# Layer-norm work moved half a block earlier in the attention projection, and the starting increments of stage semaphores issued from other engines

A Trainium2 kernel in raw Bass, reviewed for correctness before it was run.

## The reference

~~~python
import numpy as np
import jax
import jax.numpy as jnp
def _softmax(x, axis=-1):
    return jax.nn.softmax(x, axis=axis)
def _gelu(x):
    return jax.nn.gelu(x, approximate=True)
def _silu(x):
    return jax.nn.silu(x)
def _sigmoid(x):
    return jax.nn.sigmoid(x)
def _layernorm(x, axis=-1, eps=1e-05):
    m = jnp.mean(x, axis=axis, keepdims=True)
    v = jnp.var(x, axis=axis, keepdims=True)
    return (x - m) / jnp.sqrt(v + eps)
def _scatter_add(tgt, idx, src, axis=0):
    return tgt.at[idx].add(src)
def _segment_sum(src, seg, n):
    return jax.ops.segment_sum(src, seg, n)
kernel_name = 'mk_hybrid_d1_jaxref_r4_6f4303'
def setup_inputs(seed: int=0):
    np.random.seed(seed)
    _w = jnp.asarray
    def _L0_attn_a_setup():
        import jax, jax.numpy as jnp
        import numpy as np
        B, S, DIM = (4, 1024, 256)
        ERR_CLIP = 5.0
        GRAD_CLIP = 1.0
        INIT_STD = 0.02
        def _silu_deriv(x):
            s = jax.nn.sigmoid(x)
            return s * (1.0 + x * (1.0 - s))
        def _forward(x, Wk, Wv, Wq, Wout, W0, W1, Wg_decay, bg_decay, Wg_lr, bg_lr, Wg_mom, bg_mom):
            k = x @ Wk.T
            v = x @ Wv.T
            q = x @ Wq.T
            alpha = jax.nn.sigmoid(jnp.mean(x @ Wg_decay.T + bg_decay))
            lr = jax.nn.sigmoid(jnp.mean(x @ Wg_lr.T + bg_lr))
            eta = jax.nn.sigmoid(jnp.mean(x @ Wg_mom.T + bg_mom))
            W0d = jax.lax.stop_gradient(W0)
            W1d = jax.lax.stop_gradient(W1)
            pre1 = k @ W0d.T
            a1 = jax.nn.silu(pre1)
            pred = a1 @ W1d.T
            scale = 2.0 / float(S)
            err = jnp.clip(pred - v, -ERR_CLIP, ERR_CLIP)
            d2 = scale * err
            g1 = jnp.clip(jnp.einsum('bsd,bse->de', d2, a1), -GRAD_CLIP, GRAD_CLIP)
            d1 = d2 @ W1d * _silu_deriv(pre1)
            g0 = jnp.clip(jnp.einsum('bsd,bse->de', d1, k), -GRAD_CLIP, GRAD_CLIP)
            m0 = eta * jnp.zeros_like(W0) - lr * g0
            m1 = eta * jnp.zeros_like(W1) - lr * g1
            W0n = (1.0 - alpha) * W0 + m0
            W1n = (1.0 - alpha) * W1 + m1
            h = jax.nn.silu(q @ W0n.T) @ W1n.T
            return h @ Wout.T
        key = jax.random.key(seed)
        ks = jax.random.split(key, 10)
        fan = 1.0 / np.sqrt(DIM)
        return {'x': jax.random.normal(ks[0], (B, S, DIM), jnp.float32), 'Wk': jax.random.normal(ks[1], (DIM, DIM), jnp.float32) * INIT_STD, 'Wv': jax.random.normal(ks[2], (DIM, DIM), jnp.float32) * INIT_STD, 'Wq': jax.random.normal(ks[3], (DIM, DIM), jnp.float32) * INIT_STD, 'Wout': jax.random.normal(ks[4], (DIM, DIM), jnp.float32) * INIT_STD, 'W0': jax.random.normal(ks[5], (DIM, DIM), jnp.float32) * fan, 'W1': jax.random.normal(ks[6], (DIM, DIM), jnp.float32) * fan, 'Wg_decay': jax.random.normal(ks[7], (1, DIM), jnp.float32) * INIT_STD, 'bg_decay': jnp.full((1,), -4.0, jnp.float32), 'Wg_lr': jax.random.normal(ks[8], (1, DIM), jnp.float32) * INIT_STD, 'bg_lr': jnp.zeros((1,), jnp.float32), 'Wg_mom': jax.random.normal(ks[9], (1, DIM), jnp.float32) * INIT_STD, 'bg_mom': jnp.zeros((1,), jnp.float32)}
    _L0_attn_a_in = _L0_attn_a_setup()
    def _L0_attn_b_setup():
        import math
        import jax, jax.numpy as jnp
        import numpy as np
        D_MODEL = 256
        N_HEADS = 16
        D_K = D_MODEL // N_HEADS
        D_C = 64
        B, S = (2, 512)
        key = jax.random.key(seed)
        ks = jax.random.split(key, 7)
        sd = lambda fan_in: 1.0 / math.sqrt(fan_in)
        return {'x': jax.random.normal(ks[0], (B, S, D_MODEL), dtype=jnp.float32), 'W_dq': jax.random.uniform(ks[1], (D_MODEL, D_C), minval=-sd(D_MODEL), maxval=sd(D_MODEL), dtype=jnp.float32), 'W_uq': jax.random.uniform(ks[2], (D_C, N_HEADS * D_K), minval=-sd(D_C), maxval=sd(D_C), dtype=jnp.float32), 'W_dkv': jax.random.uniform(ks[3], (D_MODEL, D_C), minval=-sd(D_MODEL), maxval=sd(D_MODEL), dtype=jnp.float32), 'W_uk': jax.random.uniform(ks[4], (D_C, N_HEADS * D_K), minval=-sd(D_C), maxval=sd(D_C), dtype=jnp.float32), 'W_uv': jax.random.uniform(ks[5], (D_C, N_HEADS * D_K), minval=-sd(D_C), maxval=sd(D_C), dtype=jnp.float32), 'W_o': jax.random.uniform(ks[6], (N_HEADS * D_K, D_MODEL), minval=-sd(N_HEADS * D_K), maxval=sd(N_HEADS * D_K), dtype=jnp.float32)}
    _L0_attn_b_in = _L0_attn_b_setup()
    def _L0_ffn_setup():
        import jax, jax.numpy as jnp
        import numpy as np
        TOPK = 8
        BN_EPS = 1e-05
        key = jax.random.key(seed)
        ks = jax.random.split(key, 5)
        b, n, d = (2, 256, 256)
        h, nk, kd = (8, 64, 128)
        ne = nk * nk
        scale = 0.02
        return {'inputs': jax.random.normal(ks[0], (b, n, d), jnp.float32), 'gamma': jnp.ones((d,), jnp.float32), 'beta': jnp.zeros((d,), jnp.float32), 'w_q': jax.random.normal(ks[1], (2 * h * kd, d), jnp.float32) * scale, 'keys': jax.random.normal(ks[2], (h, nk, 2, kd), jnp.float32) * scale, 'key_in': jax.random.normal(ks[3], (ne, d), jnp.float32) * scale, 'key_out': jax.random.normal(ks[4], (ne, d), jnp.float32) * scale}
    _L0_ffn_in = _L0_ffn_setup()
    _d = {'L0_attn_a_x': _L0_attn_a_in['x'], 'L0_attn_a_Wk': _L0_attn_a_in['Wk'], 'L0_attn_a_Wv': _L0_attn_a_in['Wv'], 'L0_attn_a_Wq': _L0_attn_a_in['Wq'], 'L0_attn_a_Wout': _L0_attn_a_in['Wout'], 'L0_attn_a_W0': _L0_attn_a_in['W0'], 'L0_attn_a_W1': _L0_attn_a_in['W1'], 'L0_attn_a_Wg_decay': _L0_attn_a_in['Wg_decay'], 'L0_attn_a_bg_decay': _L0_attn_a_in['bg_decay'], 'L0_attn_a_Wg_lr': _L0_attn_a_in['Wg_lr'], 'L0_attn_a_bg_lr': _L0_attn_a_in['bg_lr'], 'L0_attn_a_Wg_mom': _L0_attn_a_in['Wg_mom'], 'L0_attn_a_bg_mom': _L0_attn_a_in['bg_mom'], 'L0_attn_b_W_dq': _L0_attn_b_in['W_dq'], 'L0_attn_b_W_uq': _L0_attn_b_in['W_uq'], 'L0_attn_b_W_dkv': _L0_attn_b_in['W_dkv'], 'L0_attn_b_W_uk': _L0_attn_b_in['W_uk'], 'L0_attn_b_W_uv': _L0_attn_b_in['W_uv'], 'L0_attn_b_W_o': _L0_attn_b_in['W_o'], 'L0_ffn_gamma': _L0_ffn_in['gamma'], 'L0_ffn_beta': _L0_ffn_in['beta'], 'L0_ffn_w_q': _L0_ffn_in['w_q'], 'L0_ffn_keys': _L0_ffn_in['keys'], 'L0_ffn_key_in': _L0_ffn_in['key_in'], 'L0_ffn_key_out': _L0_ffn_in['key_out']}
    _x0 = _d['L0_attn_a_x']
    _d['L0_attn_a_x'] = jax.random.normal(jax.random.fold_in(jax.random.key(seed), 1), (2, 2048, 256), dtype=_x0.dtype)
    del _x0
    return _d
def reference(L0_attn_a_x, L0_attn_a_Wk, L0_attn_a_Wv, L0_attn_a_Wq, L0_attn_a_Wout, L0_attn_a_W0, L0_attn_a_W1, L0_attn_a_Wg_decay, L0_attn_a_bg_decay, L0_attn_a_Wg_lr, L0_attn_a_bg_lr, L0_attn_a_Wg_mom, L0_attn_a_bg_mom, L0_attn_b_W_dq, L0_attn_b_W_uq, L0_attn_b_W_dkv, L0_attn_b_W_uk, L0_attn_b_W_uv, L0_attn_b_W_o, L0_ffn_gamma, L0_ffn_beta, L0_ffn_w_q, L0_ffn_keys, L0_ffn_key_in, L0_ffn_key_out):
    def _L0_attn_a_ref(x, Wk, Wv, Wq, Wout, W0, W1, Wg_decay, bg_decay, Wg_lr, bg_lr, Wg_mom, bg_mom):
        import jax, jax.numpy as jnp
        import numpy as np
        B, S, DIM = (4, 1024, 256)
        ERR_CLIP = 5.0
        GRAD_CLIP = 1.0
        INIT_STD = 0.02
        def _silu_deriv(x):
            s = jax.nn.sigmoid(x)
            return s * (1.0 + x * (1.0 - s))
        def _forward(x, Wk, Wv, Wq, Wout, W0, W1, Wg_decay, bg_decay, Wg_lr, bg_lr, Wg_mom, bg_mom):
            k = x @ Wk.T
            v = x @ Wv.T
            q = x @ Wq.T
            alpha = jax.nn.sigmoid(jnp.mean(x @ Wg_decay.T + bg_decay))
            lr = jax.nn.sigmoid(jnp.mean(x @ Wg_lr.T + bg_lr))
            eta = jax.nn.sigmoid(jnp.mean(x @ Wg_mom.T + bg_mom))
            W0d = jax.lax.stop_gradient(W0)
            W1d = jax.lax.stop_gradient(W1)
            pre1 = k @ W0d.T
            a1 = jax.nn.silu(pre1)
            pred = a1 @ W1d.T
            scale = 2.0 / float(S)
            err = jnp.clip(pred - v, -ERR_CLIP, ERR_CLIP)
            d2 = scale * err
            g1 = jnp.clip(jnp.einsum('bsd,bse->de', d2, a1), -GRAD_CLIP, GRAD_CLIP)
            d1 = d2 @ W1d * _silu_deriv(pre1)
            g0 = jnp.clip(jnp.einsum('bsd,bse->de', d1, k), -GRAD_CLIP, GRAD_CLIP)
            m0 = eta * jnp.zeros_like(W0) - lr * g0
            m1 = eta * jnp.zeros_like(W1) - lr * g1
            W0n = (1.0 - alpha) * W0 + m0
            W1n = (1.0 - alpha) * W1 + m1
            h = jax.nn.silu(q @ W0n.T) @ W1n.T
            return h @ Wout.T
        return _forward(x, Wk, Wv, Wq, Wout, W0, W1, Wg_decay, bg_decay, Wg_lr, bg_lr, Wg_mom, bg_mom)
    def _L0_attn_b_ref(x, W_dq, W_uq, W_dkv, W_uk, W_uv, W_o):
        import math
        import jax, jax.numpy as jnp
        import numpy as np
        D_MODEL = 256
        N_HEADS = 16
        D_K = D_MODEL // N_HEADS
        D_C = 64
        B, S = (2, 512)
        Bx, Sx, _ = x.shape
        c_q = x @ W_dq
        Q = (c_q @ W_uq).reshape(Bx, Sx, N_HEADS, D_K)
        c_kv = x @ W_dkv
        K = (c_kv @ W_uk).reshape(Bx, Sx, N_HEADS, D_K)
        V = (c_kv @ W_uv).reshape(Bx, Sx, N_HEADS, D_K)
        scores = jnp.einsum('bqhd,bkhd->bhqk', Q, K) / math.sqrt(D_K)
        causal = jnp.tril(jnp.ones((Sx, Sx), dtype=bool))
        scores = jnp.where(causal, scores, -jnp.inf)
        attn = jax.nn.softmax(scores, axis=-1)
        out = jnp.einsum('bhqk,bkhd->bqhd', attn, V).reshape(Bx, Sx, N_HEADS * D_K)
        return out @ W_o
    def _L0_ffn_ref(inputs, gamma, beta, w_q, keys, key_in, key_out):
        import jax, jax.numpy as jnp
        import numpy as np
        TOPK = 8
        BN_EPS = 1e-05
        b, n, d = inputs.shape
        h, nk, _, kd = keys.shape
        k = TOPK
        x = inputs.reshape(b * n, d)
        mu = jnp.mean(x, axis=0)
        var = jnp.mean(jnp.square(x - mu), axis=0)
        xn = (x - mu) * jax.lax.rsqrt(var + BN_EPS) * gamma + beta
        q = (xn @ w_q.T).reshape(b, n, 2, h, kd).transpose(2, 0, 1, 3, 4)
        sim = jnp.einsum('pbnhd,hkpd->pbnhk', q, keys)
        s, i = jax.lax.top_k(sim, k)
        sx, sy = (s[0], s[1])
        ix, iy = (i[0], i[1])
        all_scores = (sx[..., :, None] + sy[..., None, :]).reshape(b, n, h, k * k)
        all_idx = (ix[..., :, None] * nk + iy[..., None, :]).reshape(b, n, h, k * k)
        scores, pk = jax.lax.top_k(all_scores, k)
        idx = jnp.take_along_axis(all_idx, pk, axis=-1)
        w_down = key_in[idx]
        w_up = key_out[idx]
        o = jnp.einsum('bnd,bnhkd->bnhk', inputs, w_down)
        o = jax.nn.gelu(o, approximate=False) * jax.nn.softmax(scores, axis=-1)
        return jnp.einsum('bnhk,bnhkd->bnd', o, w_up)
    x = L0_attn_a_x
    x = x + _L0_attn_a_ref(_layernorm(x, axis=-1), L0_attn_a_Wk, L0_attn_a_Wv, L0_attn_a_Wq, L0_attn_a_Wout, L0_attn_a_W0, L0_attn_a_W1, L0_attn_a_Wg_decay, L0_attn_a_bg_decay, L0_attn_a_Wg_lr, L0_attn_a_bg_lr, L0_attn_a_Wg_mom, L0_attn_a_bg_mom)
    x = x + _L0_ffn_ref(_layernorm(x, axis=-1), L0_ffn_gamma, L0_ffn_beta, L0_ffn_w_q, L0_ffn_keys, L0_ffn_key_in, L0_ffn_key_out)
    x = x + _L0_attn_b_ref(_layernorm(x, axis=-1), L0_attn_b_W_dq, L0_attn_b_W_uq, L0_attn_b_W_dkv, L0_attn_b_W_uk, L0_attn_b_W_uv, L0_attn_b_W_o)
    x = x + _L0_ffn_ref(_layernorm(x, axis=-1), L0_ffn_gamma, L0_ffn_beta, L0_ffn_w_q, L0_ffn_keys, L0_ffn_key_in, L0_ffn_key_out)
    return x
_drawn_inputs = setup_inputs
def setup_inputs(seed=0):
    import zlib
    import numpy as np
    out = dict(_drawn_inputs(seed))
    spreads = {'L0_ffn_gamma': (1.0, 0.6), 'L0_ffn_beta': (0.0, 0.8)}
    factors = {'L0_attn_a_Wg_decay': 200.0,
     'L0_attn_a_Wg_lr': 8.0,
     'L0_attn_b_W_dq': 8.0,
     'L0_attn_b_W_uq': 8.0,
     'L0_attn_b_W_dkv': 4.65,
     'L0_attn_b_W_uk': 8.0,
     'L0_attn_b_W_uv': 4.589,
     'L0_attn_b_W_o': 4.653,
     'L0_ffn_w_q': 8.0,
     'L0_ffn_keys': 8.0,
     'L0_ffn_key_in': 8.0,
     'L0_ffn_key_out': 8.0}
    for name, (base, spread) in spreads.items():
        noise = np.random.default_rng([zlib.crc32(name.encode()), seed]).standard_normal(out[name].shape)
        drawn = base * np.exp(spread * noise) if base else spread * noise
        out[name] = jnp.asarray(drawn.astype(out[name].dtype))
    for name, factor in factors.items():
        out[name] = (out[name] * factor).astype(out[name].dtype)
    return out
~~~

## The kernel before

This version passed the check below.

Parts that the change does not touch are left out, as marked.

~~~python
from contextlib import ExitStack
import concourse.bass as bass
from concourse import mybir
F32, F16, BF16 = mybir.dt.float32, mybir.dt.float16, mybir.dt.bfloat16
U16 = mybir.dt.uint16
ALU, ACT, AX = mybir.AluOpType, mybir.ActivationFunctionType, mybir.AxisListType
P = 128
D = 256
DH = D // P
BATCH, SEQ = 2, 2048
T = BATCH * SEQ
BLK = 512
BT = BLK // P
NBLK = T // BLK
CH = 256
NCH = T // CH
LN_EPS = 1e-5
ONE = 1
class Chain:
    def __init__(self, eng, sem, base=0):
        self.eng, self.sem, self.base, self.n = eng, sem, base, 0
    def mark(self, ins):
# ... lines 23 to 26 left out
    def link(self, ins):
        self.mark(ins)
        self.wait()
def newton_reciprocal(nc, chain, out, root, var_eps, tmp):
    chain.link(nc.vector.reciprocal(out, root))
    chain.link(nc.vector.tensor_tensor(tmp[:], out, out, ALU.mult))
# ... lines 33 to 35 left out
LNB = 4
LN_LINKS = LNB * (BT + BT + 5)
def layer_norm_pass(nc, sem, tag, x_dram, xt_dram, ident_dram, feature_stats=None, xln_dram=None,
                    prefetch=None, last_loads=None, last_root=None, last_statistics=None):
    with ExitStack() as ctx:
        def sb(name, shape, dt=F32):
            return ctx.enter_context(nc.sbuf_tensor(tag + name, shape, dt))
# ... lines 43 to 48 left out
        pxt = [ctx.enter_context(nc.psum_tensor(f"{tag}pxt{u}", [P, DH, BLK], F32)) for u in range(2)]
# ... lines 50 to 59 left out
        NK = BLK // CH
# ... lines 61 to 65 left out
        def two_before(eng, what, b, u):
            eng.wait_ge(what, ONE + (b - 1 if u >= 1 else b))
        @block.sync
        def _(sp):
# ... lines 70 to 89 left out
            for u in range(LNB):
                sp.wait_ge(xln_ready, ONE + NBLK - LNB + u + 1)
                stores(NBLK - LNB + u, u)
                if last_loads is not None and u == 0:
# ... lines 94 to 97 left out
            for u in range(2):
                sp.wait_ge(xt_stored[u], ONE + 16 * NBLK // 2 * NK)
                if xln_dram is not None:
                    sp.wait_ge(xln_stored[u], ONE + 16 * NBLK // 2)
        @block.tensor
        def _(pe):
# ... lines 104 to 114 left out
        def _(act):
            def root(b, u):
                act.wait_ge(var_ready, ONE + b + 1)
                nc.scalar.activation(rstd[:, u, :], var_eps[:, u, :], ACT.Sqrt).then_inc(root_ready, 1)
# ... lines 119 to 133 left out
        def _(dve):
            def statistics(b, u, chain):
                for t in range(BT):
                    chain.mark(nc.vector.bn_stats(ln_stats[:, u, t, :], xin[u][:, t, :]))
# ... lines 138 to 143 left out
            def deviations(b, u, chain):
                dve.wait_ge(root_ready, ONE + b + 1)
                chain.link(newton_reciprocal(nc, chain, rstd[:, u, :], rstd[:, u, :], var_eps[:, u, :], ln_tmp))
            def normalise(b, u, k):
                two_before(dve, xt_ready, b, u)
                if xln_dram is not None:
# ... lines 150 to 174 left out
            if last_statistics is not None:
                dve.wait_ge(counted, ONE + NBLK)
                last_statistics(dve)
NH, NK, KD, TOPK = 8, 64, 128, 8
NE = NK * NK
NSUB = 2 * NH * NK
HK = NH * TOPK
BN_EPS = 1e-5
NX = NE // P
PS, PAIR = 16, 2
NS = P // PS
NG = NX // 2
HR, WR = 2, 2
XT_AT, EXP_AT, TURN_AT = 0, 2, 6
SCORE_STEPS = 4
E_SCALE = 16.0
def identity_prepare(nc, sem, ident_dram):
    with ExitStack() as ctx:
        ident = ctx.enter_context(nc.sbuf_tensor("ip_ident", [P, P], F32))
# ... lines 194 to 196 left out
        def _(pool):
            nc.gpsimd.memset(ident[:], 0.0).then_inc(ident_zero, 1)
            pool.wait_ge(ident_zero, ONE + 1)
            nc.gpsimd.affine_select(out=ident[:], in_=ident[:], compare_op=ALU.not_equal, fill=1.0, base=0,
# ... lines 201 to 206 left out
def product_key_memory(nc, sem, tag, x_dram, y_dram, xt_dram, ident_dram, wct_dram, kin_dram, kout_dram, gamma, beta):
    with ExitStack() as ctx:
        def sb(name, shape, dt=F32):
            return ctx.enter_context(nc.sbuf_tensor(tag + name, shape, dt))
# ... lines 211 to 230 left out
        with ExitStack() as first:
            def fb(name, shape, dt=F32):
                return first.enter_context(nc.sbuf_tensor(tag + name, shape, dt))
# ... lines 234 to 265 left out
def routed_experts(nc, sem, tag, x_dram, y_dram, xt_dram, ident, xt_in, wct, kin_t, kout, scale, shift, consts_loaded,
                   xt_loaded, weights_loaded, kout_loaded, hidden):
    with ExitStack() as ctx:
        def sb(name, shape, dt=F32):
            return ctx.enter_context(nc.sbuf_tensor(tag + name, shape, dt))
        def pb(name, shape):
            return ctx.enter_context(nc.psum_tensor(tag + name, shape, F32))
# ... lines 273 to 320 left out
        PAIRS = ((0, 0), (0, 1), (1, 0))
# ... lines 322 to 335 left out
        def _(pool):
# ... lines 337 to 340 left out
            def split_xt(c, slot):
                pool.wait_ge(xt_copied, ONE + c + 1)
                nc.gpsimd.tensor_tensor(xt[slot][:, 1, :, :], xt_in[:], xt[slot][:, 0, :, :], ALU.subtract).then_inc(xt_lo_ready, 1)
            def split_weighted(c, slot, s):
                pool.wait_ge(hi_ready, ONE + c * NS + s + 1)
                if s + 2 < NS or s + 1 < NS and exists(c + 1):
                    pool.wait_ge(hot_ready, ONE + c * NS + s + 3)
                hi, lo = step_parts(slot, s)
                nc.gpsimd.tensor_tensor(lo, weighted[s % WR], hi, ALU.subtract).then_inc(lo_ready, 1)
            def one(c, slot):
                for s in range(NS):
# ... lines 352 to 382 left out
        def _(pe):
# ... lines 384 to 409 left out
            EXPERT_STEPS = 12
# ... lines 411 to 471 left out
        def _(act):
            def normalise(c):
                act.wait_ge(xt_loaded, ONE + c * 16 + 16)
                above(act, sim_ready, 2 * c)
# ... lines 476 to 496 left out
            def gelu(c, slot, g):
                act.wait_ge(hid_ready, ONE + c * NG + g + 1)
                above(act, out_read, (c - 2) * NG + g + 1 if not isinstance(c, int) or c > 1 else 0)
                nc.scalar.activation(hidden[slot][:, 2 * g:2 * g + 2, :], p_hid[g % 2][:], ACT.Gelu, scale=1.0 / E_SCALE).then_inc(gelu_ready, 1)
            def round_weighted(c, slot, s):
# ... lines 502 to 504 left out
            def one(c, slot):
                nxt = exists(c + 1)
                for s in range(NS):
                    if s == 0 and exists(c - 1):
                        gelu(c, slot, NG - 1)
                    if s and nxt:
                        gelu(c + 1, 1 - slot, 2 * s - 1)
                    if s == XT_AT and exists(c + 2):
                        normalise(c + 2)
                        copy_xt(c + 2, slot)
                    if s == EXP_AT and nxt:
                        exponent(c + 1)
                    if s and nxt:
                        gelu(c + 1, 1 - slot, 2 * s)
                    if s == TURN_AT and nxt:
                        copy_picks(c + 1, 1 - slot)
                    round_weighted(c, slot, s)
                    if s == 0 and nxt:
                        gelu(c + 1, 1 - slot, 0)
                    if exists(c + 2):
                        if s % SCORE_STEPS == SCORE_STEPS - 1:
                            copy_scores(c + 2, s // SCORE_STEPS)
            act.wait_ge(base_ready, ONE + 1)
            normalise(0)
            copy_xt(0, 0)
            copy_scores(0, 0)
            copy_scores(0, 1)
            for g in range(NG):
                gelu(0, 0, g)
                if g == NG // 2:
                    normalise(1)
                    copy_xt(1, 1)
            exponent(0)
# ... lines 538 to 542 left out
        def _(dve):
            PICK_STEPS = 13
# ... lines 545 to 646 left out
            def one(c, slot):
                chain = Chain(dve, steps, (c + 1) * PICK_STEPS)
                more = exists(c + 1)
                for s in range(NS):
                    weigh(c, slot, s)
                    if s == NS - 1 and exists(c - 1):
                        add_residual(c - 1)
                    if more:
# ... lines 655 to 700 left out
ERR_CLIP, GRAD_CLIP = 5.0, 1.0
ERR_SCALE = 2.0 / 1024.0
NT = T // P
def memory_prepare(nc, sem, ident_dram, Wk, Wv, Wout, W0, W1, w):
    with ExitStack() as ctx:
        def sb(name, shape, dt=F32):
            return ctx.enter_context(nc.sbuf_tensor(name, shape, dt))
# ... lines 708 to 712 left out
        pt = [ctx.enter_context(nc.psum_tensor(f"mp_pt{i}", [P, DH, D], F32)) for i in range(len(order))]
        pw = ctx.enter_context(nc.psum_tensor("mp_pw", [P, DH, D], F32))
        loaded = sem("mp_loaded")
        turned, copied, product = sem("mp_turned"), sem("mp_copied"), sem("mp_product")
        block = ctx.enter_context(nc.Block())
        @block.sync
        def _(sp):
            sp.dma_start(ident[:], ident_dram).then_inc(loaded, 16)
# ... lines 721 to 723 left out
        def _(pe):
            pe.wait_ge(loaded, ONE + 16 * (len(order) + 1))
            for i, name in enumerate(order):
                for a in range(DH):
# ... lines 728 to 744 left out
def memory_gradients(nc, sem, xln_dram, xt_dram, ident_dram, w, grad1, grad0t, experts):
    RING = 8
    w_q, keys, key_in, key_out, wct_dram, kin_dram, kout_dram = experts
    with ExitStack() as ctx:
        def sb(name, shape, dt=F32):
            return ctx.enter_context(nc.sbuf_tensor("mg_" + name, shape, dt))
        def ring(name, shape, n=RING, dt=F32):
            return [sb(f"{name}{i}", shape, dt) for i in range(n)]
        def pb(name):
            return ctx.enter_context(nc.psum_tensor("mg_" + name, [P, DH * P * 2], F32))
# ... lines 755 to 767 left out
        XG, SLOTS = 4, 4
# ... lines 769 to 777 left out
        N_KEYT, N_WCT, N_KIN, N_KOUT = NH // 4, 4, DH * NX // XG, NX // XG
        FIRST_KIN = N_KEYT + N_WCT
        N_PREP, KOUT_AT = FIRST_KIN + N_KIN, 3
        assert N_PREP <= NT and (N_KOUT - 1) * KOUT_AT + 1 < NT
        block = ctx.enter_context(nc.Block())
        def above(eng, what, value):
# ... lines 784 to 790 left out
        def kin_item(n):
            return (n - FIRST_KIN) if FIRST_KIN <= n < N_PREP else None
        def kout_item(n):
            return n // KOUT_AT if n % KOUT_AT == 0 and n // KOUT_AT < N_KOUT else None
        @block.sync
        def _(sp):
            sp.dma_start(ident[:], ident_dram).then_inc(ident_loaded, 16)
# ... lines 798 to 802 left out
            def load_kin(j):
                above(sp, prep_taken, FIRST_KIN + DH * (j - SLOTS + 1) if j >= SLOTS else 0)
                sp.dma_start(kin[j % SLOTS][:], key_in.rearrange("(x y) d -> y x d", y=P)[:, j * XG:(j + 1) * XG, :]).then_inc(
                    kin_loaded[j % SLOTS], 16)
# ... lines 807 to 825 left out
            for n in range(RING, NT + 3):
# ... lines 827 to 834 left out
                if kin_item(done) is not None:
                    store_kin(kin_item(done))
                    j = kin_item(done) // DH
                    if kin_item(done) % DH == DH - 1 and j + SLOTS < N_KIN // DH:
                        load_kin(j + SLOTS)
                if n < NT:
# ... lines 841 to 851 left out
        def _(pe):
            def prepare(n):
# ... lines 854 to 859 left out
                elif n < FIRST_KIN:
                    dh, side = (n - N_KEYT) // 2, (n - N_KEYT) % 2
                    for h in range(NH):
                        last = nc.tensor.matmul(p_prep[:, h * NK:(h + 1) * NK], wq[:, side * NH + h, dh * P:(dh + 1) * P],
                                                keys_t[:, h, :, side], start=True, stop=True)
                else:
                    i = kin_item(n)
                    j, dh = i // DH, i % DH
# ... lines 868 to 871 left out
            def step(n, m):
# ... lines 873 to 905 left out
                if valid(n - 3):
# ... lines 907 to 909 left out
                    for h in range(DH):
                        nc.tensor.matmul(p_grad1[:, h * D:(h + 1) * D], err[m3][:, h * P:(h + 1) * P], a1[m3][:],
                                         start=first and h == 0, stop=end, skip_group_check=True)
                    for h in range(DH):
                        last = nc.tensor.matmul(p_grad0t[:, h * D:(h + 1) * D], xln[m3][:, h * P:(h + 1) * P], d1[m3][:],
                                                start=first and h == 0, stop=end, skip_group_check=True)
                    last.then_inc(s["grads_added"], 1)
                if 4 <= n < 4 + N_PREP:
# ... lines 918 to 992 left out
def memory_update(nc, sem, ident_dram, feature_stats, gate_w, gate_b, W0_t, Wq, w, grad1, grad0t, first_w, second_w):
    with ExitStack() as ctx:
        def sb(name, shape, dt=F32):
            return ctx.enter_context(nc.sbuf_tensor("mu_" + name, shape, dt))
        NGATE = 3
# ... lines 998 to 1002 left out
        p_gate = ctx.enter_context(nc.psum_tensor("mu_p_gate", [P, 512], F32))
        p_g0, p_first, p_second = (ctx.enter_context(nc.psum_tensor("mu_" + n, [P, DH, D], F32)) for n in ("p_g0", "p_first", "p_second"))
# ... lines 1005 to 1008 left out
        block = ctx.enter_context(nc.Block())
        @block.sync
        def _(sp):
            sp.dma_start(wq[:], Wq.rearrange("(h p) d -> p h d", p=P)).then_inc(loaded, 16)
# ... lines 1013 to 1079 left out
def memory_read(nc, sem, x_dram, y_dram, xt_dram, first_w, second_w):
    with ExitStack() as ctx:
        def pair(name, shape):
            return [ctx.enter_context(nc.sbuf_tensor(f"mr_{name}{u}", shape, F32)) for u in range(2)]
        xt, sig, hid = pair("xt", [P, DH, CH]), pair("sig", [P, DH, CH]), pair("hid", [P, DH, CH])
        x, y = pair("x", [P, 2, D]), pair("y", [P, 2, D])
        p_pre = [ctx.enter_context(nc.psum_tensor(f"mr_p_pre{u}", [P, DH, CH], F32)) for u in range(2)]
        p_out = [ctx.enter_context(nc.psum_tensor(f"mr_p_out{u}", [P, 2, D], F32)) for u in range(2)]
# ... lines 1088 to 1093 left out
        block = ctx.enter_context(nc.Block())
        @block.sync
        def _(sp):
            def load_xt(u, i):
# ... lines 1098 to 1177 left out
def neural_memory(nc, sem, x_dram, y_dram, xln_dram, xt_dram, ident_dram, Wk, Wv, Wq, Wout, W0, W1, gate_w, gate_b, experts):
    with ExitStack() as ctx:
        def sb(name, shape=(P, DH, D)):
            return ctx.enter_context(nc.sbuf_tensor("nm_" + name, list(shape), F32))
        w = {n: sb(n) for n in ("Wk", "W1", "W0T", "WkT", "minusWvT", "W1T", "WoutT", "W0WkT")}
        grad1, grad0t, first_w, second_w = sb("grad1"), sb("grad0t"), sb("first_w"), sb("second_w")
        feature_stats = sb("feature_stats", (P, DH, NBLK, 6))
        memory_prepare(nc, sem, ident_dram, Wk, Wv, Wout, W0, W1, w)
        layer_norm_pass(nc, sem, "nm_ln_", x_dram, xt_dram, ident_dram, feature_stats, xln_dram=xln_dram)
# ... lines 1187 to 1189 left out
AH, DK, DC = 16, 16, 64
HG = 4
NU = BATCH * AH // HG
GD = HG * DK
QT, QB, STEP = SEQ // P, SEQ // BLK, BLK // P
PAIRS = ((0, 0), (0, 1), (1, 0), (0, 2), (2, 0), (1, 1))
KS_ROWS = len(PAIRS) * DK
M_ROWS = 3
VC = DK + 1
NEG = -1e30
UNIT = sum(STEP * qb + STEP for qb in range(QB))
LOAD_AT, LOAD_EVERY = 2, 2
RING = 3
LEAD, CATCH_UP = 0.58, 1.6
def piece_columns(qt, kb):
    return min(BLK, (qt + 1) * P - kb * BLK)
def attention_project(nc, sem, x_dram, qk_dram, v_dram, ident_dram, W_dq, W_dkv, W_uq, W_uk, W_uv):
    with ExitStack() as ctx:
        def sb(name, shape, dt=F32):
            return ctx.enter_context(nc.sbuf_tensor("ap_" + name, shape, dt))
        def pair(name, shape, dt=F32):
            return [sb(f"{name}{u}", shape, dt) for u in range(2)]
        def pb(name, shape):
            return ctx.enter_context(nc.psum_tensor("ap_" + name, shape, F32))
        XIN = 3
# ... lines 1215 to 1233 left out
        STORES = 16 * 5
# ... lines 1235 to 1237 left out
        def above(eng, what, value):
            if value > 0:
                eng.wait_ge(what, ONE + value)
        @block.sync
        def _(sp):
            def load(m):
# ... lines 1244 to 1255 left out
            for n in range(NCH):
                b, j, u = n // per, n % per, n % 2
                if u == 0 and n // 2 + XIN < NBLK:
                    load(n // 2 + XIN)
                sp.wait_ge(s["v_copied"], ONE + n + 1)
# ... lines 1261 to 1268 left out
            for u in range(2):
                sp.wait_ge(stored[u], ONE + STORES * NCH // 2)
        @block.gpsimd
        def _(pool):
            for n in "qkv":
                nc.gpsimd.memset(up[n][:], 0.0).then_inc(up_zero, 1)
        @block.tensor
        def _(pe):
# ... lines 1277 to 1294 left out
            transpose(1)
            for n in range(NCH):
                u = n % 2
                if n + 2 < NCH:
                    transpose(n + 2)
                if n + 1 < NCH:
                    compress(n + 1)
                pe.wait_ge(s["c_copied"], ONE + n + 1)
                for name in "qk":
                    above(pe, s["rest_" + name], n - 1)
                    for h in range(DH):
                        last = nc.tensor.matmul(p_up[name][u][:, h, :], up[name][:, h * P:(h + 1) * P], ct[u][:], start=True, stop=True)
                    last.then_inc(s[name + "_ready"], 1)
                above(pe, s["v_copied"], n)
                for t in range(2):
                    last = nc.tensor.matmul(p_v[:, t, :], ct[u][:, t * P:(t + 1) * P], up["v"][:], start=True, stop=True)
                last.then_inc(s["v_ready"], 1)
        @block.scalar
        def _(act):
            def root(m):
                act.wait_ge(s["var_ready"], ONE + m + 1)
                nc.scalar.activation(rstd[m % 2][:], var_eps[m % 2][:], ACT.Sqrt).then_inc(s["root_ready"], 1)
            def copy_xt(n):
                act.wait_ge(s["xt_ready"], ONE + n + 1)
                above(act, s["c_ready"], n - 1)
                nc.scalar.copy(xt[n % 2][:], p_xt[:]).then_inc(s["xt_copied"], 1)
            def copy_compressed(n):
                act.wait_ge(s["c_ready"], ONE + n + 1)
                above(act, s["v_ready"], n - 1)
                nc.scalar.copy(ct[n % 2][:], p_c[n % 2][:, 0:CH]).then_inc(s["c_copied"], 1)
            root(0)
            root(1)
            copy_xt(0)
            copy_xt(1)
            copy_compressed(0)
            act.wait_ge(v_ones, ONE + 2)
            for n in range(NCH):
                u = n % 2
                if n + 2 < NCH:
                    copy_xt(n + 2)
                above(act, stored[u], n // 2 * STORES)
                for name in "qk":
                    act.wait_ge(s[name + "_ready"], ONE + n + 1)
                    nc.scalar.mul(parts[name][u][:, 0, :, :], p_up[name][u][:], scale[name]).then_inc(s["first_" + name], 1)
                if n + 1 < NCH:
                    copy_compressed(n + 1)
                act.wait_ge(s["v_ready"], ONE + n + 1)
                for t in range(2):
                    last = nc.scalar.copy(v[u][:, :, t, :, 0:DK], p_v[:, t, :].rearrange("p (g h c) -> p g h c", h=HG, c=DK))
                last.then_inc(s["v_copied"], 1)
                for name in "qk":
                    act.wait_ge(s["rest_" + name], ONE + n + 1)
                    nc.scalar.copy(parts[name][u][:, 1, :, :], rest[name][u][:]).then_inc(s["second_" + name], 1)
                if u == 0 and n // 2 + 2 < NBLK:
                    root(n // 2 + 2)
        @block.vector
        def _(dve):
            chain = Chain(dve, s["ln_steps"])
            def statistics(m):
                dve.wait_ge(x_loaded[m % XIN], ONE + (m // XIN + 1) * 16)
                above(dve, s["xln_ready"], m - 1)
                for t in range(BT):
                    chain.mark(nc.vector.bn_stats(ln_stats[m % 2][:, t, :], xin[m % XIN][:, t, :]))
                chain.wait()
                nc.vector.memset(gate[:], 0.0)
                for t in range(BT):
                    chain.mark(nc.vector.bn_aggr(mv[m % 2][:, t, :], ln_stats[m % 2][:, t, :]))
                chain.wait()
                nc.vector.tensor_scalar_add(var_eps[m % 2][:], mv[m % 2][:, :, 1], LN_EPS).then_inc(s["var_ready"], 1)
            def normalise(m):
                dve.wait_ge(s["root_ready"], ONE + m + 1)
                chain.link(newton_reciprocal(nc, chain, rstd[m % 2][:], rstd[m % 2][:], var_eps[m % 2][:], ln_tmp))
                above(dve, s["xt_ready"], 2 * (m - 1))
                for t in range(BT):
                    last = nc.vector.tensor_scalar(xln[m % 2][:, t, :], xin[m % XIN][:, t, :], mv[m % 2][:, t, 0:1],
                                                   rstd[m % 2][:, t:t + 1], ALU.subtract, ALU.mult)
                last.then_inc(s["xln_ready"], 1)
            for u in range(2):
                nc.vector.memset(v[u][:, :, :, :, DK:DK + 1].rearrange("p g t h c -> p (g t h) c"), 1.0).then_inc(v_ones, 1)
            statistics(0)
            normalise(0)
            statistics(1)
            normalise(1)
            for n in range(NCH):
                u, ahead = n % 2, n // 2 + 2
                for name in "qk":
                    dve.wait_ge(s["first_" + name], ONE + n + 1)
                    above(dve, s["third_" + name], n - 1)
                    nc.vector.scalar_tensor_tensor(rest[name][u][:], p_up[name][u][:], scale[name], parts[name][u][:, 0, :, :],
                                                   ALU.mult, ALU.subtract).then_inc(s["rest_" + name], 1)
                if ahead < NBLK:
                    if u == 0:
                        statistics(ahead)
                    else:
                        normalise(ahead)
                for name in "qk":
                    dve.wait_ge(s["second_" + name], ONE + n + 1)
                    nc.vector.tensor_tensor(parts[name][u][:, 2, :, :], rest[name][u][:], parts[name][u][:, 1, :, :],
                                            ALU.subtract).then_inc(s["third_" + name], 1)
def attention_plan():
    steps = [(n, qb, kt) for n in range(NU) for qb in range(QB) for kt in range(STEP * qb + STEP)]
    weight = [2 * 2 * (BLK - P * max(0, kt - STEP * qb)) + 400 for n, qb, kt in steps]
    unit_weight = float(sum(weight)) / NU
    def block_pieces(n, qb):
        return [("max", n, h, qt, kb) for h in range(HG) for qt in range(STEP * qb, STEP * qb + STEP) for kb in range(qb + 1)]
    def cost(piece):
        kind, n, h, qt, kb = piece
        return piece_columns(qt, kb) + 120
    blocks = [(n, qb) for n in range(NU) for qb in range(QB)]
    starts = [steps.index((n, qb, 0)) for n, qb in blocks]
    ends = [s + STEP * qb + STEP - 1 for s, (n, qb) in zip(starts, blocks)]
    pieces = [p for b in blocks for p in block_pieces(*b)]
    unit_cost = float(sum(map(cost, pieces))) / NU
    last_of = {}
    for k, (_, n, h, qt, kb) in enumerate(pieces):
        last_of[n * QB + qt // STEP] = k
    AHEAD = 2
    first, one = last_of[AHEAD - 1] + 1, last_of[0] + 1
    prologue = pieces[:one] + [("r", 0)] + pieces[one:one + 3] + [("m", 0)] + pieces[one + 3:first]
    k, done, passed = first, sum(map(cost, pieces[:first])) / unit_cost, 0.0
    begin, turns, reduced, closed = done, [], [], list(range(1, AHEAD))
    for g in range(len(steps)):
        passed += weight[g] / unit_weight
        target = min(begin + CATCH_UP * passed, LEAD + passed)
        here = [("m", b) for b in reduced]
        front = [("r", b) for b in closed]
        reduced, closed = closed, []
        fresh = []
        while k < len(pieces) and done + cost(pieces[k]) / unit_cost / 2 < target:
            fresh.append(pieces[k])
            done += cost(pieces[k]) / unit_cost
# ... lines 1426 to 1428 left out
        turns.append(here + fresh[:1] + front + fresh[1:])
    assert k == len(pieces) and not closed and not reduced
    for b, e in enumerate(ends[:-1]):
        turns[e + 2].append(("o", b))
# ... lines 1433 to 1436 left out
def attention_units(nc, sem, qk_dram, v_dram, ao_dram, ident_dram):
    steps, turns, starts, ends, prologue = attention_plan()
    NST, SLOTS, ROWS = len(steps), 3, HG * STEP
    with ExitStack() as ctx:
        def sb(name, shape, dt=F32):
            return ctx.enter_context(nc.sbuf_tensor("at_" + name, shape, dt))
        def pb(name, shape):
            return ctx.enter_context(nc.psum_tensor("at_" + name, shape, F32))
# ... lines 1445 to 1466 left out
        N_LOADS = 2 * len(PAIRS) + 1
# ... lines 1468 to 1471 left out
        def unit_loaded(eng, n):
            eng.wait_ge(loaded[n % SLOTS], ONE + (n // SLOTS + (n % SLOTS != 0)) * 16 * N_LOADS)
        @block.gpsimd
        def _(pool):
            nc.gpsimd.memset(mask_rows[:], 0.0).then_inc(s["mask_zero"], 1)
            nc.gpsimd.memset(mask_cols[:], 0.0).then_inc(s["mask_zero"], 1)
            pool.wait_ge(s["mask_zero"], ONE + 2)
            nc.gpsimd.affine_select(out=mask_rows[:], in_=mask_rows[:], compare_op=ALU.is_ge, fill=NEG, base=0,
                                    pattern=[[-1, P]], channel_multiplier=1).then_inc(s["made"], 1)
            nc.gpsimd.affine_select(out=mask_cols[:], in_=mask_cols[:], compare_op=ALU.is_ge, fill=NEG, base=0,
                                    pattern=[[1, P]], channel_multiplier=-1).then_inc(s["made"], 1)
            for i in range(SLOTS):
                if i == 0:
                    pool.wait_ge(s["made"], ONE + 3)
                for h in range(HG):
                    for c in range(QB):
                        last = nc.gpsimd.memset(k[i][KS_ROWS:KS_ROWS + M_ROWS, h, c * BLK:(c + 1) * BLK], 1.0)
                last.then_inc(s["ones_set"], 1)
        @block.sync
        def _(sp):
            def first_queries(c):
# ... lines 1493 to 1495 left out
            def load(n, i):
                slot = n % SLOTS
                if i < N_LOADS - 1:
# ... lines 1499 to 1501 left out
                    sp.dma_start(tile[slot][r * DK:(r + 1) * DK, :, :], src).then_inc(loaded[slot], 16)
                else:
                    sp.dma_start(v[slot][:].rearrange("p t h c -> p (t h c)"), v_dram[n, :, :]).then_inc(loaded[slot], 16)
            def rows(b):
# ... lines 1506 to 1525 left out
            for g in range(NST):
                n, i = g // UNIT, (g % UNIT - LOAD_AT) // LOAD_EVERY
                for m, begin in ((n + 2, n * UNIT), (1, 0)):
                    due = g % UNIT >= LOAD_AT and (g % UNIT - LOAD_AT) % LOAD_EVERY == 0 and i < N_LOADS
                    if m == 1:
                        due, i = g < N_LOADS, g
                    if due and m < NU:
                        above(sp, s["pv_done"], max(g - 1, begin))
                        load(m, i)
                for turn in turns[g]:
                    if turn[0] == "m":
                        rows(turn[1])
                    if turn[0] == "o":
                        store(turn[1])
            store(len(ends) - 1)
            for i in range(2):
                sp.wait_ge(stored[i], ONE + 16 * len(ends) // 2)
        @block.tensor
        def _(pe):
# ... lines 1545 to 1572 left out
            def take_turns(of_step):
                for turn in of_step:
# ... lines 1575 to 1578 left out
                    elif turn[0] == "max":
                        kind, n, h, qt, kb = turn
                        if n and (h, qt, kb) == (0, 0, 0):
                            unit_loaded(pe, n)
                        if n == 0 and qt % STEP == 0 and (h, kb) == (0, 0):
                            pe.wait_ge(first_loaded[qt // STEP], ONE + 16 * 2 * len(PAIRS))
                        row_scores(n, h, qt, kb)
            def scores(g, pair):
# ... lines 1587 to 1615 left out
            for g in range(NST):
                if steps[g][2] == 0:
                    pe.wait_ge(s["m_loaded"], ONE + (starts.index(g) + 1) * 16 * M_ROWS * HG)
                a, b = (len(turns[g]) + 1) // 3, (2 * len(turns[g]) + 1) // 3
                scores(g, 0)
                take_turns(turns[g][:a])
# ... lines 1622 to 1626 left out
            weigh_values(NST - 1)
            turn_output(len(ends) - 1)
        @block.scalar
        def _(act):
            def first_keys_of(c):
                for i in range(len(PAIRS)):
                    r = (i + len(PAIRS) // 2) % len(PAIRS)
                    src = qk_dram[1, PAIRS[r][1], 0:GD, c * BLK:(c + 1) * BLK].rearrange("(h d) t -> d h t", d=DK)
                    act.dma_start(k[0][r * DK:(r + 1) * DK, :, c * BLK:(c + 1) * BLK], src).then_inc(first_loaded[c], 16)
# ... lines 1636 to 1641 left out
            for g in range(NST):
# ... lines 1643 to 1649 left out
                if g - 1 in ends:
                    copy_out(ends.index(g - 1))
            copy_out(len(ends) - 1)
        @block.vector
        def _(dve):
# ... lines 1655 to 1671 left out
            def split_maxima(b):
# ... lines 1673 to 1683 left out
                number += 1
            def normalise(b):
                nonlocal number
                dve.wait_ge(s["turn_ready"], ONE + number + 1)
# ... lines 1688 to 1696 left out
            def take_turns(of_step):
                for turn in of_step:
                    if turn[0] == "o":
                        normalise(turn[1])
                    elif turn[0] == "m":
                        split_maxima(turn[1])
                    elif turn[0] == "r":
                        maxima(turn[1])
                    else:
                        take_max(turn)
            dve.wait_ge(s["ident_loaded"], ONE + 16)
# ... lines 1708 to 1715 left out
            for g in range(NST):
                take_turns(turns[g])
            normalise(len(ends) - 1)
def attention_output(nc, sem, x_dram, y_dram, ao_dram, ident_dram, W_o):
    with ExitStack() as ctx:
        def pair(name, shape):
            return [ctx.enter_context(nc.sbuf_tensor(f"ao_{name}{u}", shape, F32)) for u in range(2)]
        NG_ = AH // HG
        ident, wo = (ctx.enter_context(nc.sbuf_tensor("ao_" + n, sh, F32)) for n, sh in (("ident", [P, P]), ("wo", [P, DH, D])))
        rows, rows_t, x, y = pair("rows", [P, 2, NG_, GD]), pair("rows_t", [P, DH, CH]), pair("x", [P, 2, D]), pair("y", [P, 2, D])
        p_t = [ctx.enter_context(nc.psum_tensor(f"ao_p_t{u}", [P, DH, CH], F32)) for u in range(2)]
        p_y = [ctx.enter_context(nc.psum_tensor(f"ao_p_y{u}", [P, 2, D], F32)) for u in range(2)]
# ... lines 1728 to 1732 left out
        block = ctx.enter_context(nc.Block())
        @block.sync
        def _(sp):
            sp.dma_start(ident[:], ident_dram).then_inc(consts, 16)
# ... lines 1737 to 1797 left out
            turn(1, BATCH * n_it - 1)
            product(0, BATCH * n_it - 1)
            product(1, BATCH * n_it - 1)
        @block.scalar
        def _(act):
            with act.Fori(0, BATCH * n_it) as i:
                for u in range(2):
                    act.wait_ge(turned[u], ONE + i + 1)
                    act.wait_ge(summed[u], ONE + i)
                    nc.scalar.copy(rows_t[u][:], p_t[u][:]).then_inc(copied[u], 1)
        @block.vector
        def _(dve):
            with dve.Fori(0, BATCH * n_it) as i:
                for u in range(2):
                    dve.wait_ge(summed[u], ONE + i + 1)
                    dve.wait_ge(x_loaded[u], ONE + i * 16 + 16)
                    dve.wait_ge(y_stored[u], ONE + i * 16)
                    nc.vector.tensor_tensor(y[u][:], p_y[u][:], x[u][:], ALU.add).then_inc(y_ready[u], 1)
def attention(nc, sem, x_dram, y_dram, qk_dram, v_dram, ao_dram, ident_dram, W_dq, W_uq, W_dkv, W_uk, W_uv, W_o):
    with ExitStack() as ctx:
        attention_project(nc, sem, x_dram, qk_dram, v_dram, ident_dram, W_dq, W_dkv, W_uq, W_uk, W_uv)
        attention_units(nc, sem, qk_dram, v_dram, ao_dram, ident_dram)
        attention_output(nc, sem, x_dram, y_dram, ao_dram, ident_dram, W_o)
class StageSemaphores:
    def __init__(self, nc):
        self.nc, self.sems = nc, []
    def __enter__(self):
        return self.sem
    def sem(self, name):
        self.sems.append(self.nc.alloc_semaphore(name=name))
        self.nc.sync.sem_inc(self.sems[-1], ONE)
        return self.sems[-1]
    def __exit__(self, kind, value, trace):
        if kind is None:
            self.nc.all_engine_barrier()
            self.nc.clear_and_free_semaphores(self.sems)
            self.nc.all_engine_barrier()
def hybrid_block(nc, a, out):
    def scratch(name, shape, dt=F32):
        return nc.dram_tensor(name, shape, dt, kind="Internal").ap()
    x = a["L0_attn_a_x"].rearrange("b s d -> (b s) d")
    y = out.rearrange("b s d -> (b s) d")
    x1, x2, x3, xln = (scratch(n, (T, D)) for n in ("x1", "x2", "x3", "xln"))
    xt = scratch("xt", (NCH, P, DH, CH))
    ident = scratch("ident", (P, P))
    wct, kin = scratch("wct", (P, DH, NSUB)), scratch("kin_t", (P, 2, DH, NE), F16)
    kout = scratch("kout_parts", (P, 2, NX, D), F16)
    qk = scratch("qk", (2, 3, BATCH * D, SEQ), BF16)
    v = scratch("v", (NU, P, QT * HG * VC))
    ao = scratch("attn_rows", (NU, SEQ, GD))
    def m(name):
        return a["L0_attn_a_" + name]
    def b(name):
        return a["L0_attn_b_" + name]
    def f(name):
        return a["L0_ffn_" + name]
    with StageSemaphores(nc) as sem:
        identity_prepare(nc, sem, ident)
    with StageSemaphores(nc) as sem:
        neural_memory(nc, sem, x, x1, xln, xt, ident, m("Wk"), m("Wv"), m("Wq"), m("Wout"), m("W0"), m("W1"),
                      [m("Wg_decay"), m("Wg_lr"), m("Wg_mom")], [m("bg_decay"), m("bg_lr"), m("bg_mom")],
# ... lines 1859 to 1865 left out
def kernel(**inputs):
# ... lines 1867 to 1872 left out
    for name, value in inputs.items():
        a = _np.ascontiguousarray(value)
        arrays[f"in_{name}"] = a
        aps[name] = nc.dram_tensor(f"in_{name}", a.shape, _mybir.dt.from_np(a.dtype), kind="ExternalInput").ap()
    out = nc.dram_tensor("out", (BATCH, SEQ, D), F32, kind="ExternalOutput").ap()
# ... lines 1878 to 1881 left out
~~~

## The change

The attention projection runs its layer norm one chunk earlier. Block 2's statistics and root are done before the chunk loop, even chunks normalise a block whose root is already available, and odd chunks take the statistics of the next block. As before, VectorE does not wait on ScalarE's square root in the middle of a chunk. `StageSemaphores.sem` also deals its initial `ONE` increments over gpsimd, scalar, vector and tensor, so that the sync queue can issue a stage's first loads without first stepping through dozens of semaphore instructions.

~~~diff
--- before.py
+++ after.py
@@ -1321,10 +1321,10 @@
             def copy_compressed(n):
                 act.wait_ge(s["c_ready"], ONE + n + 1)
                 above(act, s["v_ready"], n - 1)
                 nc.scalar.copy(ct[n % 2][:], p_c[n % 2][:, 0:CH]).then_inc(s["c_copied"], 1)
-            root(0)
-            root(1)
+            for m in range(3):
+                root(m)
             copy_xt(0)
             copy_xt(1)
             copy_compressed(0)
             act.wait_ge(v_ones, ONE + 2)
@@ -1344,10 +1344,10 @@
                 last.then_inc(s["v_copied"], 1)
                 for name in "qk":
                     act.wait_ge(s["rest_" + name], ONE + n + 1)
                     nc.scalar.copy(parts[name][u][:, 1, :, :], rest[name][u][:]).then_inc(s["second_" + name], 1)
-                if u == 0 and n // 2 + 2 < NBLK:
-                    root(n // 2 + 2)
+                if u == 1 and n // 2 + 3 < NBLK:
+                    root(n // 2 + 3)
         @block.vector
         def _(dve):
             chain = Chain(dve, s["ln_steps"])
             def statistics(m):
@@ -1374,20 +1374,21 @@
             statistics(0)
             normalise(0)
             statistics(1)
             normalise(1)
+            statistics(2)
             for n in range(NCH):
-                u, ahead = n % 2, n // 2 + 2
+                u, ahead = n % 2, n // 2 + 2 + n % 2
                 for name in "qk":
                     dve.wait_ge(s["first_" + name], ONE + n + 1)
                     above(dve, s["third_" + name], n - 1)
                     nc.vector.scalar_tensor_tensor(rest[name][u][:], p_up[name][u][:], scale[name], parts[name][u][:, 0, :, :],
                                                    ALU.mult, ALU.subtract).then_inc(s["rest_" + name], 1)
                 if ahead < NBLK:
                     if u == 0:
+                        normalise(ahead)
+                    else:
                         statistics(ahead)
-                    else:
-                        normalise(ahead)
                 for name in "qk":
                     dve.wait_ge(s["second_" + name], ONE + n + 1)
                     nc.vector.tensor_tensor(parts[name][u][:, 2, :, :], rest[name][u][:], parts[name][u][:, 1, :, :],
                                             ALU.subtract).then_inc(s["third_" + name], 1)
@@ -1824,9 +1825,10 @@
     def __enter__(self):
         return self.sem
     def sem(self, name):
         self.sems.append(self.nc.alloc_semaphore(name=name))
-        self.nc.sync.sem_inc(self.sems[-1], ONE)
+        engines = (self.nc.gpsimd, self.nc.scalar, self.nc.vector, self.nc.tensor)
+        engines[len(self.sems) % len(engines)].sem_inc(self.sems[-1], ONE)
         return self.sems[-1]
     def __exit__(self, kind, value, trace):
         if kind is None:
             self.nc.all_engine_barrier()
~~~

## The check

The check is the build for the chip, then a run in the instruction-level simulator with its race detector on. The run must end, and the outputs must be finite and agree with the reference within bounds. The ways it can end:

A. it passes
B. a data race: two accesses to the same memory (SBUF, PSUM or DRAM) that nothing orders, a PSUM bank conflict among them
C. a semaphore race: a wait that different increments can meet, or an increment or clear that is not ordered with a wait and can change what the wait sees
D. deadlock or hang: instructions wait on each other for ever, whether the build finds the cycle, the simulator stops, or the run times out
E. NaN or inf turns up in an output or on the way
F. wrong values: finite, but they differ from the reference by more than the check allows
G. a read of memory that was never written or still holds another tile's data, or an access out of bounds
H. the build refuses the kernel: no space, an operand or instruction that the hardware rules do not allow, or a check of the builder such as low-precision accumulation
I. the chip stops the program with an error

## The review, before the run

**Layer-norm order on VectorE.** `ahead = n // 2 + 2 + n % 2` gives N2 at n=0, S3 at n=1, N3 at n=2, S4 at n=3. With the prologue the order is S0 N0 S1 N1 S2 N2 S3 N3, exactly as before and only earlier. No block is skipped or repeated, and `ln_steps` counts are unchanged.

**Two-slot buffers.** S(m) still waits `above(dve, s["xln_ready"], m - 1)`, which is N(m-2). So `mv`, `var_eps` and `ln_stats` are free, and `rstd` is too, because root(m) waits for S(m). For S2 the wait is `xln_ready` ≥ 2. Safe.

**ScalarE roots.** `root(2)` needs `var_ready` ≥ 4. S2 follows N1, which needs only root(1), so nothing there depends on `copy_xt`. In the loop, root(n//2+3) at odd n waits for the S that VectorE runs in the same n, before its third-part subtraction. N at the next even n finds the root done. Roots 0 to NBLK-1 each occur once. No cycle.

**Loads.** S(j+3) at n=2j+1 needs load(j+3). Sync issues it at n=2j, before that trip's `v_copied` wait. Sync needs only trip 2j-1 finished, and VectorE has already passed that trip. The slot needs N(j), also done. The loop begins with load(3), so loads 0 to 2 should be in the hidden prologue. Safe.

**`xln` reuse.** N2 at n=0 waits `xt_ready` ≥ 3, and transposes 0 and 1 precede the TensorE loop. N3 at n=2 needs transpose(3), issued at TensorE n=1. Safe. PSUM use, dtypes and arithmetic are untouched.

**Starting increments.** Previously every `ONE` came from sync before sync's first DMA. Any producer that depended on a load was therefore ordered after every `ONE` in its block. That ordering made `ONE + k` mean the k-th producer increment.

Now semaphores go in turn to scalar, vector, tensor and gpsimd. The engines run independent streams ordered only by semaphores (the Trainium skill, "Trainium Architecture — The Big Picture"). No barrier is visible between the `sem_inc` calls and the Block bodies; the barriers shown are in `__exit__`.

A wait for the full total still needs `ONE`: `v_ones` at `ONE + 2`, `mask_zero` at `ONE + 2`, or a first 16-count load whose slot is not refilled before its reader passes. Waits of `ONE + 0` on reuse are also fine where their producer comes later.

The doubtful waits are those whose producer can run two ahead:

- `xln_ready` in the projection: N0 and N1 both increment it before TensorE need have passed its first wait at 2. For m=1, `above(dve, s["xt_ready"], 2 * (m - 1))` is no wait at all. The value 2 can be `ONE` plus N0, or N0 plus N1 with `ONE` absent. A gpsimd `ONE` need not be ordered before either side.
- `c_ready`: compress(0) and compress(1) can both finish before ScalarE's `copy_compressed(0)` waits for 2. `ONE` from scalar, tensor or vector is ordered by program order or data. `ONE` from gpsimd is ordered only if hidden weight waits happen to cover it.
- `layer_norm_pass` shows no gpsimd body, so a gpsimd `ONE` there has no natural edge to producer or consumer. A tensor `ONE` on a vector-to-scalar semaphore can be equally loose.

The data would still be right, since a missing `ONE` only makes a wait demand more producer work. A detector that asks which increments can satisfy a wait should still object. One semaphore in four lands on gpsimd across every stage, so some run-ahead semaphore very likely gets a foreign, unordered `ONE`.

What could save it is a barrier at Block entry, which is not shown, or a detector that follows only actual arrival order. `__exit__` clears between two barriers, so the clears stay ordered.

Least trust: `engines[len(self.sems) % len(engines)].sem_inc(self.sems[-1], ONE)`.

A 0.30, B 0.04, C 0.57, D 0.03, E 0.01, F 0.01, G 0.01, H 0.02, I 0.01

Forecast: C.

## The result

The version failed with a semaphore race.

~~~text
SemaphoreRace: DVE (I-20656) increments semaphore 106:ap_xln_ready from 2 to 3 and is not ordered after SP (I-19836)'s wait for it >= 2, which can be met by PE (I-19799) (incremented it to 1) and also by this update: on hardware the wait may pass after either.
~~~

## The repair

A later version passed the same check. Against the failing version:

~~~diff
--- before.py
+++ after.py
@@ -1820,20 +1820,19 @@
         attention_units(nc, sem, qk_dram, v_dram, ao_dram, ident_dram)
         attention_output(nc, sem, x_dram, y_dram, ao_dram, ident_dram, W_o)
 class StageSemaphores:
     def __init__(self, nc):
         self.nc, self.sems = nc, []
     def __enter__(self):
         return self.sem
     def sem(self, name):
         self.sems.append(self.nc.alloc_semaphore(name=name))
-        engines = (self.nc.gpsimd, self.nc.scalar, self.nc.vector, self.nc.tensor)
-        engines[len(self.sems) % len(engines)].sem_inc(self.sems[-1], ONE)
+        self.nc.sync.sem_inc(self.sems[-1], ONE)
         return self.sems[-1]
     def __exit__(self, kind, value, trace):
         if kind is None:
             self.nc.all_engine_barrier()
             self.nc.clear_and_free_semaphores(self.sems)
             self.nc.all_engine_barrier()
 def hybrid_block(nc, a, out):
     def scratch(name, shape, dt=F32):
         return nc.dram_tensor(name, shape, dt, kind="Internal").ap()
~~~

## Why

**Cause.** The fault is in `StageSemaphores.sem`: `engines[len(self.sems) % len(engines)].sem_inc(self.sems[-1], ONE)`. Before the change, sync issued every starting increment. Now each comes from gpsimd, scalar, vector or tensor in turn. The message shows that the `ONE` of `ap_xln_ready` fell to TensorE ("PE … incremented it to 1").

**The increments.** Apart from `ONE`, `xln_ready` is raised once per `normalise(m)` on VectorE. With `ONE` first, the count goes 0 to 1. `normalise(0)` takes it from 1 to 2, and `normalise(1)` from 2 to 3. The DVE update "from 2 to 3" is therefore `normalise(1)`.

**The wait.** SP's wait for at least 2 is `ONE + 1`, so it was meant to be met by `ONE` plus `normalise(0)`. Its line is in a part left out. The value fits sync's reload of the first `xin` slot, which with `XIN = 3` is `load(3)`, after `normalise(0)` has read that slot. This placing is an inference.

**What is missing.** In the code shown, the two VectorE increments wait for no work of TensorE's. A starting increment of a semaphore they do wait on may come from TensorE, but the refusal indicates that none orders this `ONE` ahead of them.
- In `normalise`, `above(dve, s["xt_ready"], 2 * (m - 1))` has the values -2 and 0 for m = 0 and 1, so no wait is issued.
- In `statistics`, `above(dve, s["xln_ready"], m - 1)` has -1 and 0, again no wait.
- `root(0)` and `root(1)` wait only for `var_ready`.

Nor does `normalise(1)` wait for sync to have passed its wait. If TensorE's `ONE` is late, the two VectorE increments alone bring the semaphore to 2, and the wait is met by `normalise(1)`. If `ONE` is early, it is met by `normalise(0)`. The check refuses a wait that different increments can meet. In the reported run `ONE` did land first; the objection is to the missing order.

**Why the repair works.** The repair restores `self.nc.sync.sem_inc(self.sems[-1], ONE)`. `ONE` is then ahead of the wait in sync's own stream. It is also ahead of sync's loads, and so ahead of both normalisations, which follow `dve.wait_ge(x_loaded[m % XIN], ...)`. The count is 1 before VectorE can raise it, so `normalise(0)` alone brings it to 2 and `normalise(1)` can no longer be the increment that satisfies the wait. This cures the ambiguity with a real order and does not hide it from the check.

**What has nothing to do with it.** The moved `statistics`, `normalise` and `root` calls all stay in the version that passes, so they are not the cause. `normalise(0)` and `normalise(1)` were already ahead of the chunk loop in the old code, so the new starting increments with the old layer-norm order should fail in the same way; not run.

**Not settled.** The check names one pair. Whether other semaphores, in this stage or the one after it, would also be refused is not shown. Whether dealing the increments to other engines and adding a barrier before the block would pass was not run.

## On a chip

For this pair, as far as the code shown goes, only the checker objects: a `ONE` that lands after `normalise(0)` makes the `>= 2` wait hold until `ONE` or `normalise(1)` has come as well, which is stricter than intended, and TensorE's increment still arrives, so there is no hang. This rests on the arithmetic of the code shown (every wait shown is `ONE` plus a count, and the clears stand between two barriers in `__exit__`); no chip run is shown.

## The review in hindsight

The forecast letter and the line it trusted least were both right. The deciding step was to ask what had made `ONE + k` mean the k-th increment, and to find that sync's program order had done so. It then looked for a producer that can run two ahead, and picked `xln_ready`, with N0 and N1 and the empty `above(dve, s["xt_ready"], 2 * (m - 1))`.

The pair it named was not the one reported. It wrote "N0 and N1 both increment it before TensorE need have passed its first wait at 2" and built the case on a gpsimd `ONE`. In the run TensorE supplied the `ONE` and sync held the wait. With a TensorE `ONE`, TensorE's own wait would have been covered by program order.

The review had the sync side in hand under "Loads": "The slot needs N(j), also done". It checked that edge for deadlock and slot reuse, but did not carry it to the paragraph on starting increments. Asking for every engine that waits on `xln_ready`, and not just the main consumer, would have pointed to sync's wait, though its line and the order that dealt this `ONE` to TensorE are in parts left out.

Its remark that the data would stay right also agrees with the arithmetic for this pair.

## What to carry to other kernels

When a semaphore starts from an offset increment, find what orders that increment before every wait and before the producer's increments; moving it to another engine can remove both orders at once. For each wait at offset plus k, ask whether the producer can reach k plus the offset on its own before the waiter has passed; if so, and if nothing orders the offset increment ahead of the wait or ahead of the producer's increments, the wait can be met in two ways, which the check refuses. Go through every engine that waits on the semaphore, the slot-reuse wait of the loading queue included. The check can object even when each way of meeting the wait leaves the data right.
